# A change to a kernel

A Trainium2 kernel in Tile. Each change is traced through the code before it is run; then its result is given, and at the end why.

## The inputs

From the reference program:

~~~python
kernel_name = 'mk_cond_resid_d1_seqx_r4_d36b50'
def setup_inputs(seed: int=0):
    np.random.seed(seed)
    _w = jnp.asarray
    def _rec_inputs():
        import jax
        import jax.numpy as jnp
        _rk = jax.random.key(seed)
        x = -0.0005207 + 1.001 * jax.random.normal(jax.random.fold_in(_rk, 1), (8, 512, 256), jnp.float32)
        _lenS = 512 - jax.random.randint(jax.random.fold_in(_rk, 7), (8,), 0, max(1, 512 // 4) + 1, jnp.int32)
        _lenS2 = 512 - jax.random.randint(jax.random.fold_in(_rk, 8), (8,), 0, max(1, 512 // 4) + 1, jnp.int32)
        fside_Bx8_0 = jax.random.uniform(jax.random.fold_in(_rk, 11), (8, 8), jnp.float32, 0.0, 0.556406)
        condB_sharedgateprob = jax.random.uniform(jax.random.fold_in(_rk, 12), (8,), jnp.float32, 0.0, 0.794948)
        return (x, fside_Bx8_0, condB_sharedgateprob)
    x, fside_Bx8_0, condB_sharedgateprob = _rec_inputs()
    def _L0_cond_setup():
        import jax, jax.numpy as jnp
        import numpy as np
        E, B, S, D, F = (8, 2, 256, 256, 1024)
        key = jax.random.key(seed)
        ks = jax.random.split(key, 9)
        sc_d = 1.0 / np.sqrt(D)
        sc_f = 1.0 / np.sqrt(F)
        hidden_states = jax.random.normal(ks[0], (B, S, D), dtype=jnp.float32)
        gating_probs = jax.nn.softmax(jax.random.normal(ks[1], (B, E), dtype=jnp.float32), axis=-1)
        shared_gate_prob = jax.nn.sigmoid(jax.random.normal(ks[2], (B, 1), dtype=jnp.float32))
        Wg = jax.random.normal(ks[3], (E, D, F), dtype=jnp.float32) * sc_d
        Wu = jax.random.normal(ks[4], (E, D, F), dtype=jnp.float32) * sc_d
        Wd = jax.random.normal(ks[5], (E, F, D), dtype=jnp.float32) * sc_f
        Sg = jax.random.normal(ks[6], (D, F), dtype=jnp.float32) * sc_d
        Su = jax.random.normal(ks[7], (D, F), dtype=jnp.float32) * sc_d
        Sd = jax.random.normal(ks[8], (F, D), dtype=jnp.float32) * sc_f
        return {'hidden_states': hidden_states, 'gating_probs': gating_probs, 'shared_gate_prob': shared_gate_prob, 'Wg': Wg, 'Wu': Wu, 'Wd': Wd, 'Sg': Sg, 'Su': Su, 'Sd': Sd}
    _L0_cond_all = _L0_cond_setup()
    _L0_cond_in = {k: v for k, v in _L0_cond_all.items() if k in ('Wg', 'Wu', 'Wd', 'Sg', 'Su', 'Sd')}
    del _L0_cond_all
    return {'x': x, 'fside_Bx8_0': fside_Bx8_0, 'condB_sharedgateprob': condB_sharedgateprob, 'L0_cond_Wg': _L0_cond_in['Wg'], 'L0_cond_Wu': _L0_cond_in['Wu'], 'L0_cond_Wd': _L0_cond_in['Wd'], 'L0_cond_Sg': _L0_cond_in['Sg'], 'L0_cond_Su': _L0_cond_in['Su'], 'L0_cond_Sd': _L0_cond_in['Sd']}
~~~

## The kernel

This version passes the check below. Parts that the changes do not touch are left out, as marked.

~~~python
# ... lines 1 to 5 stand in the diff
from concourse.bass import ts
from concourse.masks import make_identity
from concourse._compat import with_exitstack
F32 = mybir.dt.float32
# ... lines 10 to 15 stand in the diff
    tc: tile.TileContext,
    x: bass.AP,
    gates: bass.AP,
    shared_gate: bass.AP,
    Wg: bass.AP,
    Wu: bass.AP,
    Wd: bass.AP,
    Sg: bass.AP,
    Su: bass.AP,
    Sd: bass.AP,
# ... lines 26 to 32 stand in the diff
    HF = S // 2
# ... lines 34 to 39 stand in the diff
    def cof(r, s):
        return CI[r] + 0.5 * s
    def pick(t, a, b=None):
        if b is None:
            return t[:, a : a + 1]
        step = b - a
# ... lines 46 to 52 stand in the diff
    hpool = pool("h", 6)
    apool = pool("ap", 1)
    spool = pool("s", 3)
    dpool = pool("d", 3)
    xxpool = pool("xx", 3)
    vpool = pool("V", 2)
# ... lines 59 to 74 stand in the diff
            gt.rearrange("p b e -> p (b e)"),
            gates.rearrange("b e -> (b e)").partition_broadcast(P),
        )
        ac.dma_start(sgt, shared_gate.partition_broadcast(P))
    def make_coef():
        rest = const.tile([P, B], F32, name="rest")
        gp.tensor_scalar(rest, sgt, -1.0, 1.0, ALU.mult, ALU.add)
        for e in range(E):
            gp.tensor_tensor(coef[:, e, :], gt[:, :, e], rest, ALU.mult)
        gp.tensor_copy(coef[:, E, :], sgt)
    def weights(e):
        return (Wg[e], Wu[e], Wd[e]) if e < E else (Sg, Su, Sd)
    class Unit:
        pass
    units = []
    for h in range(NH):
        for e in range(NE):
            u = Unit()
            u.n, u.h, u.e = len(units), h, e
            u.opens, u.closes = e == 0, e == NE - 1
            u.name = f"{h}_{e}"
            u.x, u.hub, u.rows, u.cols, u.h_, u.X, u.Ud, u.Wd, u.V = {}, {}, {}, {}, {}, {}, {}, {}, {}
            u.chain = {}
# ... lines 98 to 115 stand in the diff
        sp.dma_start(rawd[:, i], w[i])
    def make_ad(u, i):
        c = CI[i]
        a, A = rawd[:, i, :, 0], rawd[:, i, :, 1]
        if c == 0.0:
            return
        if c not in (1.0, -1.0):
            tmp = fpool.tile([P, 2, P], F32, tag="tmp", name=f"ad{u.name}_{i}", bufs=1)
            ac.mul(tmp, a, c)
            a, c = tmp, 1.0
        gp.tensor_tensor(A, A, a, ALU.add if c == 1.0 else ALU.subtract)
    def d_forms(u, key):
        i, j = SPS[key]
        d = CI[i] - CI[j]
        U = dpool.tile([P, 2, P], F32, tag="ud", name=f"ud{u.name}_{key}")
        W = dpool.tile([P, 2, 2, P], F32, tag="wd", name=f"wd{u.name}_{key}")
        gp.tensor_tensor(U, rawd[:, i, :, 1], rawd[:, j, :, 1], ALU.subtract)
        a = [rawd[:, n, :, 0] for n in (i, j)]
        if d != 1.0:
            for n in range(2):
                ac.mul(W[:, n], a[n], d)
                a[n] = W[:, n]
        gp.tensor_tensor(W[:, 0], U, a[0], ALU.subtract)
        gp.tensor_tensor(W[:, 1], a[1], U, ALU.subtract)
        u.Ud[key], u.Wd[key] = U, W
    class Batch:
        def __init__(self, u, name):
            self.u, self.name = u, name
            key, kind = name[:-1], name[-1]
            self.key, self.kind = key, kind
            if kind == "s":
                r = int(key)
                self.pairs = (((r, 1), (r, 0)),)
            else:
                i, j = SPS[key]
                self.ij = i, j
                if kind == "a":
                    self.pairs = (((i, 0), (j, 0)), ((i, 1), (j, 1)))
                else:
                    self.pairs = (((i, 1), (j, 0)), ((i, 0), (j, 1)))
# ... lines 156 to 172 stand in the diff
                    ac.mul(W, a, b.d[0])
                    a = W
            else:
                for k in range(2):
                    ac.mul(W[:, k], a[:, k], b.d[k])
                a = W
            if n == 0:
                gp.tensor_tensor(W, b.U, a, ALU.subtract)
            else:
                gp.tensor_tensor(W, a, b.U, ALU.subtract)
    def half(t, s):
        return t[:, s * HF : (s + 1) * HF]
    def x_forms(b, v, bb, xt):
        if b.kind == "a":
            (i, _), (j, _) = b.pairs[0]
            ve.tensor_sub(v, xt[i][:, 0], xt[j][:, 0])
            if b.d[0] != 1.0:
                ac.mul(v, v, 1.0 / b.d[0])
            ve.tensor_add(bb[:, 0], v, xt[j][:, 1])
            gp.tensor_tensor(bb[:, 1], v, xt[i][:, 1], ALU.add)
            return
        for n in range(b.n):
            (i, si), (j, sj) = b.pairs[n]
            ve.tensor_sub(half(v, n), half(xt[i][:, 0], si), half(xt[j][:, 0], sj))
            if b.d[n] != 1.0:
                ac.mul(half(v, n), half(v, n), 1.0 / b.d[n])
            ve.tensor_add(half(bb[:, 0], n), half(v, n), half(xt[j][:, 1], sj))
            gp.tensor_tensor(half(bb[:, 1], n), half(v, n), half(xt[i][:, 1], si), ALU.add)
    def x_v(b):
        b.v = fpool.tile([P, S], F32, tag="v", name=f"v{b.full}")
        if (b.u.h, b.name) in xs:
            sp.dma_start(b.v[:, : b.n * HF], xs[b.u.h, b.name][:, 0])
    def x_b(b):
        b.b = fpool.tile([P, 2, S], F32, tag="b", name=f"b{b.full}")
        at = b.u.h, b.name
        if at in xs:
            sp.dma_start(b.b[:, :, : b.n * HF], xs[at][:, 1:3])
        else:
            x_forms(b, b.v, b.b, {r: xhub[0, r] for r in range(NI) if (0, r) in xhub})
            to = xs[at] = dram.tile([P, 3, b.n * HF], F32, tag=f"xs{at[0]}_{at[1]}", name=f"xs{at[0]}_{at[1]}")
            sp.dma_start(to[:, 0], b.v[:, : b.n * HF])
            sp.dma_start(to[:, 1:3], b.b[:, :, : b.n * HF])
    def new_bank(m, name):
        return ps_g.tile([P, S], F32, tag=f"g{m}", name=name)
    def two(t):
        return t.rearrange("p (s c) -> p s c", s=2)
    def cells(t, b, m, which):
        return t[:, :, which[0]] if b.kind == "s" else pick(t[:, m], *which)
    def seed(b, m):
        if b.kind == "s" and m == 0:
            return
        bank = b.bank1[m] = new_bank(m, f"c1_{b.full}_{m}")
        ac.copy(two(bank), cells(Pt, b, m, b.J))
        ve.tensor_sub(two(bank), two(bank), cells(Pt, b, m, b.I))
    def products(b, bank, w, rhs, m):
        for n in range(2):
            one = (w[:, 0, n], half(rhs, 0)) if b.kind == "s" else (w[:, n, m], half(rhs, n))
            pe.matmul(half(bank, n), *one, start=False, stop=True, skip_group_check=True)
    def R1(b, m):
        products(b, b.bank1[1 if b.kind == "s" else m], b.U, b.v, m)
    def open_other(b, m):
        if b.kind == "s" and m == 0:
            return
        bank = b.bank1[m]
        other = b.other[m] = new_bank(0 if b.kind == "s" else m, f"c0_{b.full}_{m}")
        ve.tensor_sub(two(other), cells(Dt, b, m, b.J), two(bank))
    def silu(b, key, at):
        b.sg[key] = spool.tile([P, S], F32, tag="sg", name=f"sg{b.full}{key}")
        ac.activation(b.sg[key][:, : at.shape[-1]], at, AF.Silu)
    def feature(b, key, to, up, row):
        u = b.u
        one = b.kind == "s"
        ve.scalar_tensor_tensor(
            to, half(b.sg[key], 0) if one else two(b.sg[key]),
            coef[:, u.e, NI * u.h + row : NI * u.h + row + 1],
            up if one else two(up), ALU.mult, ALU.mult,
        )
    def R2(b, m, n):
        u = b.u
        k = 1 if b.kind == "s" else m
        bank = b.bank1[k] if n else b.other[k]
        products(b, bank, b.W[:, n], b.b[:, n], m)
        if n == 1:
            ve.tensor_add(two(bank), two(bank), cells(Dt, b, m, b.I))
        if b.kind == "s":
            row = int(b.key)
            silu(b, n, half(bank, 0))
            feature(b, n, sums[:, u.rows[row], 2 - n], half(bank, 1), row)
# ... lines 261 to 264 left out
        if (b.key, n) not in u.h_:
            u.h_[b.key, n] = hpool.tile([P, 4, HF], F32, tag="h", name=f"h{n}_{b.full}")
        slots = (0, 3) if b.kind == "a" else (2, 1) if n == 0 else (1, 2)
        feature(b, n, pick(u.h_[b.key, n], *slots), bank, b.ij[1 - n])
        if n == 1 and b.kind == "b":
            jobs.extend((u, what, G[0] + DELAY[b.key], job) for what, job in make_sums(u, b.key))
    class Hub:
        def __init__(self, u, r):
            self.u, self.r = u, r
            self.bank, self.sg = {}, {}
            self.full = f"{u.name}_{r}"
            self.kind, self.n = "h", 2
    def x_hub(hub):
        at = hub.u.h, hub.r
        if hub.u.n > 1:
            xhub[at] = xpool.tile([P, 2, S], F32, tag="x", name=f"x{hub.full}")
            sp.dma_start(xhub[at], xd[at])
        hub.x = xhub[at]
    def P_step(hub, m):
        r = hub.r
# ... lines 285 to 291 stand in the diff
    def Q_step(hub, m):
# ... lines 293 to 299 stand in the diff
            silu(hub, "d", bank)
        else:
            u.rows[r] = free_sums.pop(0)
            feature(hub, "d", pick(sums[:, u.rows[r]], 0, 3), bank, r)
        ac.copy(Dt[:, m, 2 * r : 2 * r + 2], two(bank))
    acc = {}
    jobs = []
    def tile_of(key):
        acc[key] = apool.tile([P, S], F32, tag=f"acc{key[0]}{key[1]}", name=f"acc{key[0]}{key[1]}_{key[2]}")
        return acc[key]
    def put(key, bank, s):
        if key not in acc:
            if s == 1.0:
                ac.copy(tile_of(key), bank)
            else:
                ac.mul(tile_of(key), bank, s)
        elif s == 1.0:
            ve.tensor_add(acc[key], bank, acc[key])
        elif s == -1.0:
            ve.tensor_sub(acc[key], acc[key], bank)
        else:
            ve.scalar_tensor_tensor(acc[key], bank, s, acc[key], ALU.mult, ALU.add)
    def flush(u, n):
        while any(job[0] is u and n in job[1] for job in jobs):
            jobs.pop(0)[-1]()
    def make_X(u, key):
        for g in range(2):
            X = u.X[key, g] = xxpool.tile([P, 2, HF], F32, tag="xx", name=f"X{key}{g}_{u.name}")
            ve.tensor_sub(X, group(u.h_[key, 1], g), group(u.h_[key, 0], g))
    vd = {}
    def v_tile(u, key):
        v = vpool.tile([P, S], F32, tag="V", name=f"V{key}_{u.name}")
        if not u.opens:
            sp.dma_start(v, vd[key])
        return v
    def add_V(u, key, v, bank):
        if u.closes:
            return ve.tensor_add(bank, bank, v)
        if u.opens:
# ... lines 339 to 346 stand in the diff
    BY_DMA = ("12", "13", "23")
    def make_sums(u, key):
        i, j = SPS[key]
        h0, h1 = u.h_[key, 0], u.h_[key, 1]
        if key in BY_DMA:
            def both(n, l, t):
                gp.dma_start(
                    pick(sums, n, l), t.unsqueeze(1).to_broadcast([P, 2, 4, HF]), accum_op=ALU.add
                )
            for (n, l, t) in ((i, j, h0), (j, i, h1)):
                yield (("p", n), ("q", l)), partial(both, u.rows[n], u.cols[l], t)
            return
        todo = [("q", j, h0), ("q", i, h1), ("p", i, h0), ("p", j, h1)]
        todo.sort(key=lambda job: (job[1], job[0] == "p"))
        for what, n, t in todo:
            if what == "p":
                to = at = u.rows[n]
            elif n in u.cols:
                to = at = u.cols[n]
            else:
                to, at = free_sums.pop(0), u.rows[n]
                u.cols[n] = to
            yield ((what, n),), partial(add, sums[:, to], sums[:, at], t)
    def group(t, g):
        return t[:, 2 * g : 2 * g + 2]
    def d_stage(u, what, key, k):
        if what in "rts":
            i, j = SPS[key]
            d = CI[i] - CI[j]
            if what == "r":
                u.chain[key] = ps_o.tile([P, S], F32, tag=f"po{k}", name=f"ch{key}_{u.name}")
# ... lines 378 to 390 left out
            if what == "r":
                put(("B", j, u.h), bank, 1.0)
                make_X(u, key)
                u.V[key] = v_tile(u, key)
            elif what == "t":
                put(("B", i, u.h), bank, -1.0)
            else:
                add_V(u, key, u.V[key], bank)
            if what == "s" and u.closes:
                put(("b", i, u.h), bank, 1.0 / d)
                put(("b", j, u.h), bank, -1.0 / d)
                put(("B", i, u.h), bank, 1.0)
                done.add((u.h, key))
        else:
            i = key
            flush(u, (what, i))
            bank = ps_o.tile([P, S], F32, tag=f"po{k}", name=f"{what}{i}_{u.name}")
            name = ("b" if what == "p" else "B"), i, u.h
            full = name in acc and what == "p"
            if full:
                ac.copy(bank, acc[name])
            at = u.rows[i] if what == "p" else u.cols[i]
            for g in range(2):
                pe.matmul(
                    two(bank), rawd[:, i, g, 0 if what == "p" else 1], group(sums[:, at], g),
# ... lines 416 to 419 left out
            if full:
                ac.copy(acc[name], bank)
            else:
                put(name, bank, 1.0)
            free_sums.append(at)
            if u.closes:
                done.add((u.h, what, i))
        if u.closes:
            for n in range(NI):
                need = {(u.h, "p", n), (u.h, "q", n)} | {(u.h, k) for k, v in SPS.items() if n in v}
                if need <= done and (u.h, n) not in closed:
                    closed.add((u.h, n))
                    close_row(u.h, n)
        yield
    done, closed = set(), set()
    def residual(u, r):
        xt = u.hubs[r].x
        b, Bt = acc["b", r, u.h], acc["B", r, u.h]
        ve.tensor_add(b, b, xt[:, 0])
        if CI[r] != 0.0:
            ve.scalar_tensor_tensor(Bt, xt[:, 0], CI[r], Bt, ALU.mult, ALU.add)
        for s in range(2):
            c = cof(r, s)
            if c != 0.0:
                ve.scalar_tensor_tensor(half(b, s), half(xt[:, 1], s), c, half(b, s), ALU.mult, ALU.add)
            ve.scalar_tensor_tensor(
# ... lines 446 to 477 left out
    def turn_rows(r):
        xt = xhub[0, r] = xpool.tile([P, 2, S], F32, tag="x", name=f"x0_{r}")
        for k in (1, 0):
            pt = ps_o.tile([P, S], F32, tag=f"po{k}", name=f"pt{r}_{k}")
            at = pt.rearrange("d (l t h) -> d t h l", l=4, h=32)
# ... lines 483 to 487 left out
            for s in range(2):
# ... lines 489 to 491 left out
                else:
                    ve.scalar_tensor_tensor(
                        half(xt[:, 0], s), half(xt[:, 1], s), -c, half(pt, s), ALU.mult, ALU.add
                    )
        xd[0, r] = dram.tile([P, 2, S], F32, tag=f"xd0_{r}", name=f"xd0_{r}")
        sp.dma_start(xd[0, r], xt)
    BATCHES = [k + c for k in SPS for c in "ab"] + [f"{r}s" for r in range(NI)]
    def prepare(h):
        for r in range(NI):
            to = xd[h, r] = dram.tile([P, 2, S], F32, tag=f"xd{h}_{r}", name=f"xd{h}_{r}")
            rows = xpool.tile([P, 2, S], F32, tag="x", name=f"xin{h}_{r}")
            at = x[NI * h + r].rearrange("(c r t) d -> r t c d", r=32, t=NT)
            for k in (1, 0):
                for q in range(4):
                    sp.dma_start(
                        rows[ts(q, 32), k].rearrange("r (t c d) -> r t c d", t=NT, d=32),
                        at[:, :, :, ts(4 * k + q, 32)],
# ... lines 509 to 511 left out
            both = xpool.tile([P, 2, S], F32, tag="x", name=f"xt{h}_{r}")
            ve.transpose(both[:, 1], rows[:, 1])
            yield
            ve.transpose(both[:, 0], rows[:, 0])
            for s in range(2):
                c = cof(r, s)
                if c != 0.0:
                    y = half(both[:, 0], s)
                    ve.scalar_tensor_tensor(y, half(both[:, 1], s), -c, y, ALU.mult, ALU.add)
            yield
            sp.dma_start(to, both)
            yield
        for name in BATCHES:
            b = Batch(units[NE * h], name)
            to = dram.tile([P, 3, b.n * HF], F32, tag=f"xs{h}_{name}", name=f"xs{h}_{name}")
            at = {}
            for n in sorted({p[0] for q in b.pairs for p in q}):
                at[n] = xpool.tile([P, 2, S], F32, tag="x", name=f"xf{h}_{name}_{n}")
                sp.dma_start(at[n], xd[h, n])
            yield
            yield
            for n in range(b.n):
                (i, si), (j, sj) = b.pairs[n]
                v = half(at[j][:, 0], sj)
                b0, b1 = half(at[j][:, 1], sj), half(at[i][:, 1], si)
                ve.tensor_sub(v, half(at[i][:, 0], si), v)
                ac.mul(v, v, 1.0 / b.d[n])
                ve.tensor_add(b0, b0, v)
                ve.tensor_add(b1, b1, v)
                for k, t in enumerate((v, b0, b1)):
                    sp.dma_start(half(to[:, k], n), t)
# ... lines 543 to 545 left out
    def touch_banks():
        zero = const.tile([P, P], mybir.dt.bfloat16, name="zero")
        ve.memset(zero, 0.0)
        warm = const.tile([P, 1], F32, name="warm")
        ac.activation(warm, ident[:, 0:1], AF.Silu)
        for pl, tag, n in ((ps_g, "g0", 3), (ps_g, "g1", 3), (ps_o, "po0", 1), (ps_o, "po1", 1)):
            for k in range(n):
                bank = pl.tile([P, S], F32, tag=tag, name=f"touch{tag}{k}")
                pe.matmul(
                    bank.rearrange("p (n f) -> p n f", f=P), zero,
                    zero.unsqueeze(1).to_broadcast([P, S // P, P]), start=True, stop=True,
                )
    SEQ = "01a 01b h2 02a 2s 02b 12a h3 12b 3s 03a 03b 13a h0' 13b 0s' 23a h1' 23b 1s'".split()
    items = []
    def item(u, what):
        if what[0] == "h":
            hub = Hub(u, int(what[1]))
            u.hubs[hub.r] = hub
            items.append(hub)
        else:
            items.append(Batch(u, what))
    for u in units:
        u.hubs = {}
    for what in ("h0", "0s", "h1", "1s"):
        item(units[0], what)
    for u in units:
        u.first = len(items)
        for what in SEQ:
            if what[-1] == "'":
                if u.n + 1 < len(units):
                    item(units[u.n + 1], what[:-1])
            else:
                item(u, what)
    EVEN = "r23' t23' s23' r01 t01 s01 r02 t02 s02 r03 t03 s03 q0".split()
    ODD = "p1' q1' p2' q2' p3' q3' r12 t12 s12 p0 r13 t13 s13".split()
    PERIOD = 100.0
    stages = []
    for u in units + [None]:
        n = len(units) if u is None else u.n
        for k in range(26):
            what = (EVEN, ODD)[k % 2][k // 2]
            v = n - 1 if what[-1] == "'" else n
            if 0 <= v < len(units) and (u is not None or what[-1] == "'"):
                stages.append((n, k, units[v], what[0], what[1:].rstrip("'")))
    base = {}
    G = [0]
# ... lines 592 to 599 stand in the diff
    LEAD = 2
    def d_events(n, k, u, what, key):
        if what == "r":
            i, j = SPS[key]
            if key == "01":
                load = (0, 1)
            else:
                load = {"02": (2,), "03": (3,)}.get(key, ())
            for i in load:
                make_ad(u, i)
            d_forms(u, key)
    dpos = [0]
    lpos = [0]
    def run_d(limit):
        while True:
            if not running:
                if not queue or queue[0][0] not in base or place(queue[0][0], queue[0][1], 0) > limit:
                    return
                n, k, u, what, key = queue.pop(0)
                running.append((d_stage(u, what, key, k % 2), n, k))
                next(running[0][0])
                continue
            gen, n, k = running[0]
            if place(n, k, 1) > limit:
                return
            next(gen)
            running.pop()
    AHEAD = {"01": 4}
    def ahead_d(limit):
        while lpos[0] < len(stages):
            n, k, u, what, key = stages[lpos[0]]
            if n not in base or place(n, k, 0) - AHEAD.get(key, 8) > limit:
# ... lines 632 to 635 left out
    for u in units:
        for i, k in ((0, 0), (1, 4), (2, 8), (3, 12)):
            loads.append((u.n, k, u, i))
    cpos = [0]
    def load_ahead(limit):
        while cpos[0] < len(loads):
            n, k, u, i = loads[cpos[0]]
            if n not in base or place(n, k, 0) > limit:
                return
            load_d(u, i)
            cpos[0] += 1
    prep = [None, 0]
    next_job = [0]
    TURN_AT = {0: 1, 4: 2, 5: 3}
    def tick():
# ... lines 651 to 656 stand in the diff
            jobs.pop(0)[-1]()
            next_job[0] = g + 1.5
        if prep[0] is not None and g >= prep[1]:
            next(prep[0], None)
            prep[1] = g + 6
    def begin(k):
        it = items[k]
        for u in units:
            if u.first == k:
                base[u.n] = G[0]
                if u.n == 1:
# ... lines 668 to 689 stand in the diff
        it = items[k]
        if it.kind == "h":
            P_step(it, m)
        elif it.kind != "s" or m == 1:
            R1(it, m)
        else:
            return
        tick()
    def seeded(b, m):
        if b is not None and b.kind != "h":
            seed(b, m)
    def opened(b, m):
        if b is not None and b.kind != "h":
            open_other(b, m)
    load_raw(units[0], 0)
    load_gates()
    touch_banks()
    for r in range(NI):
# ... lines 708 to 713 stand in the diff
    x_hub(items[0])
    u_form(items[1])
    w_form(items[1])
    x_v(items[1])
    for m in range(2):
        P_step(items[0], m)
    for k, it in enumerate(items):
        begin(k)
        nxt, then = (items[k + n] if k + n < len(items) else None for n in (1, 2))
        if it.kind == "h":
            for m in range(2):
                Q_step(it, m)
                tick()
                if k == 0 and m == 0:
                    seeded(nxt, 1)
                pre(k + 1, m)
                opened(nxt, m)
# ... lines 731 to 733 left out
        else:
            one = it.kind == "s"
            for m in range(2):
                pre(k + 1, m)
                if nxt is not None and nxt.kind == "s":
                    opened(nxt, m)
                if one:
                    opened(nxt, m)
                    R2(it, 1, m)
                    seeded(then, m)
                    tick()
                    continue
                R2(it, m, 0)
                seeded(then, m)
                tick()
                R2(it, m, 1)
                if nxt is not None and nxt.kind != "s":
                    opened(nxt, m)
                tick()
    base[len(units)] = G[0]
# ... lines 754 to 760 stand in the diff
    "condB_sharedgateprob",
    "L0_cond_Wg",
    "L0_cond_Wu",
    "L0_cond_Wd",
    "L0_cond_Sg",
    "L0_cond_Su",
    "L0_cond_Sd",
]
_OUTS = [((8, 512, 256), "float32")]
def kernel(**inputs):
    import numpy as _np
    import concourse.bacc as _bacc
    import concourse.tile as _tile
    from concourse import mybir as _mybir
    from concourse.bass_utils import run_bass_kernel_spmd as _run
    nc = _bacc.Bacc("TRN2", target_bir_lowering=False, num_devices=1)
    arrays, args = {}, []
    for name in _INS:
        a = _np.ascontiguousarray(inputs[name])
        arrays[f"in_{name}_dram"] = a
        args.append(nc.dram_tensor(f"in_{name}_dram", a.shape, _mybir.dt.from_np(a.dtype), kind="ExternalInput").ap())
    for i, (shape, dtype) in enumerate(_OUTS):
        dt = _mybir.dt.from_np(_np.dtype(dtype))
        args.append(nc.dram_tensor(f"out_{i}_dram", shape, dt, kind="ExternalOutput").ap())
    with _tile.TileContext(nc) as tc:
        kernel_body(tc, *args)
    r = _run(nc, [arrays], core_ids=[0])
    got = tuple(r.results[0][f"out_{i}_dram"] for i in range(len(_OUTS)))
    return got[0]
~~~

## The check

Each version is built for the chip and then run in the instruction-level simulator with its race detector on. The run must end, and the outputs must be finite and agree with the reference within bounds. A version can fail by a data race, a semaphore race, a deadlock, NaN or inf, wrong values, a read of memory that it has not written, or a refusal by the build. The simulator fills memory that was never written with NaN and refuses most reads of bytes that still belong to an earlier tile. Tile gives a tile its slot at its first write; tiles of one tag take their slots in the order in which the code first writes them, while other ready work may be reordered; a deadlock over slots is found when the kernel is built. The race detector takes semaphore waits and drains, with what follows from them, as order. Queue order serves between TensorE's matmuls and transposes, except in the row-tile case below; on another engine it does not order a compute instruction's write after an earlier compute instruction's read, whatever the distance. It also counts as data races, when nothing orders them, two engines on one PSUM bank and 32-partition quadrant, reads included; two matmuls from different row tiles of one tiling mode into one bank and quadrant; and two Pool instructions in which different Q7 cores both read or both write the same 16 partitions, the cores being counted from each operand's start partition. A wait on an engine's compute instruction covers its earlier compute instructions. Most reads of SBUF or PSUM bytes last written under another tensor's name are refused, padding included.

## Change 1, to the kernel above

~~~diff
--- before.py
+++ after.py
@@ -1,5 +1,8 @@
+import bisect
+import re
 from contextlib import ExitStack
 from functools import partial
+import numpy as np
 import concourse.bass as bass
 import concourse.tile as tile
 from concourse import mybir
@@ -10,6 +13,303 @@
 AF = mybir.ActivationFunctionType
 ALU = mybir.AluOpType
 PSUM = bass.MemoryType.PSUM
+class Buf:
+    def __init__(self, plan, pool, shape, dtype, name, tag=None, bufs=None, psum=False):
+        self.plan, self.pool, self.args = plan, pool, (shape, dtype)
+        self.kw = {"name": name, **({"tag": tag} if tag else {}), **({"bufs": bufs} if bufs else {})}
+        self.psum, self.name = psum, name
+        self.ring = None
+        if tag is not None and bufs:
+            self.ring = plan.rings.setdefault((id(pool), tag), Ring(bufs))
+        self.last, self.readers, self.ops = {}, {}, []
+        self.number = None
+        self.tile = None
+        n = 1
+        for k in shape[1:]:
+            n *= k
+        if psum:
+            at = np.zeros(n, np.int32)
+        else:
+            at = np.arange(n, dtype=np.int32) // 128
+        parts = 1 if psum else 4
+        at = at[None] + np.arange(parts, dtype=np.int32)[:, None] * (n // 128 + 1)
+        self.shadow = at.reshape([parts, *shape[1:]])
+    def real(self):
+        if self.tile is None:
+            self.tile = self.pool.tile(*self.args, **self.kw)
+        return self.tile
+class Ring:
+    def __init__(self, bufs):
+        self.bufs, self.tiles = bufs, []
+        self.next, self.free = 0, [0.0] * bufs
+class View:
+    def __init__(self, buf, shadow, steps):
+        self.buf, self.shadow, self.steps = buf, shadow, steps
+        self._cells = None
+    @property
+    def shape(self):
+        return (128, *self.shadow.shape[1:])
+    def __getitem__(self, at):
+        at = at if isinstance(at, tuple) else (at,)
+        at = tuple(slice(x.start, x.start + x.size) if isinstance(x, bass.DynSlice) else x for x in at)
+        first = at[0]
+        parts = self.buf.shadow.shape[0]
+        if first != slice(None):
+            first = slice(0, 1) if parts == 1 else slice(first.start // 32, -(-first.stop // 32))
+        return View(self.buf, self.shadow[(first, *at[1:])], [*self.steps, ("__getitem__", (at,), {})])
+    def _later(self, what, a, kw):
+        v = View(self.buf, self.shadow, [*self.steps, (what, a, kw)])
+        v._cells = self.cells()
+        return v
+    def rearrange(self, *a, **kw):
+        v = self._later("rearrange", a, kw)
+        left, right = (re.findall(r"\([^)]*\)|\w+", side) for side in a[0].split("->"))
+        names, sizes = [], []
+        for item, n in zip(left, self.shape):
+            parts = item.strip("()").split()
+            known = [kw.get(p) for p in parts]
+            rest = n
+            for x in known:
+                rest //= x or 1
+            names += parts
+            sizes += [rest if x is None else x for x in known]
+        sizes[0] = self.shadow.shape[0]
+        shadow = self.shadow.reshape(sizes)
+        if not any("(" in item for item in right):
+            v.shadow = shadow.transpose([names.index(n) for n in right])
+            v._cells = None
+        return v
+    def unsqueeze(self, *a):
+        return self._later("unsqueeze", a, {})
+    def to_broadcast(self, *a):
+        return self._later("to_broadcast", a, {})
+    def size(self):
+        n = 1
+        for k in self.shadow.shape[1:]:
+            n *= k
+        return n
+    def run(self):
+        n = 1
+        for k, step in zip(self.shadow.shape[:0:-1], self.shadow.strides[:0:-1]):
+            if step != 4 * n:
+                break
+            n *= k
+        return 4 * n
+    def cells(self):
+        if self._cells is None:
+            self._cells = np.unique(self.shadow).tolist()
+        return self._cells
+    def real(self):
+        t = self.buf.real()
+        for what, a, kw in self.steps:
+            t = getattr(t, what)(*a, **kw)
+        return t
+class Op:
+    __slots__ = (
+        "n", "engine", "took", "hold", "call", "before", "after", "allots", "bufs", "lock", "left",
+        "ready", "slack", "start", "end", "work",
+    )
+class Plan:
+    AFTER = {"DVE": 35.0, "ACT": 35.0, "POOL": 80.0, "PE": 55.0, "SP": 30.0}
+    def __init__(self):
+        self.ops, self.rings = [], {}
+    def pool(self, pool, psum=False, bufs=1):
+        return PlannedPool(self, pool, psum, bufs)
+    def add(self, engine, took, hold, call, writes, reads, lock=False, work=None):
+        op = Op()
+        op.n, op.engine, op.took, op.hold, op.call = len(self.ops), engine, took, hold, call
+        op.before, op.after, op.allots, op.bufs, op.lock, op.work = set(), [], [], set(), lock, work
+        for v, write in [(v, True) for v in writes] + [(v, False) for v in reads]:
+            buf = v.buf
+            op.bufs.add(buf)
+            if not buf.ops and buf.ring is not None:
+                ring = buf.ring
+                buf.number = len(ring.tiles)
+                ring.tiles.append(buf)
+                op.allots.append(buf)
+            for c in v.cells():
+                last = buf.last.get(c)
+                if last is not None:
+                    op.before.add(last)
+                if write:
+                    op.before.update(buf.readers.get(c, ()))
+        for v in reads:
+            for c in v.cells():
+                v.buf.readers.setdefault(c, []).append(op)
+        for v in writes:
+            for c in v.cells():
+                v.buf.last[c] = op
+                v.buf.readers[c] = []
+        op.before.discard(op)
+        for buf in op.bufs:
+            buf.ops.append(op)
+        for b in op.before:
+            b.after.append(op)
+        self.ops.append(op)
+        return op
+    def slacks(self):
+        t = 0.0
+        for op in self.ops:
+            if op.engine == "PE":
+                op.slack = t
+                t += op.hold
+            else:
+                op.slack = None
+        end = t + 20000.0
+        later = {}
+        for ring in self.rings.values():
+            for k in range(ring.bufs, len(ring.tiles)):
+                first = ring.tiles[k].ops[0]
+                for op in ring.tiles[k - ring.bufs].ops:
+                    if op is not first:
+                        later.setdefault(op.n, []).append(first)
+        for op in reversed(self.ops):
+            s = end if op.slack is None else op.slack
+            for nxt in op.after + later.get(op.n, []):
+                if nxt.n > op.n:
+                    s = min(s, nxt.slack - op.took - self.AFTER[nxt.engine])
+            op.slack = s
+    def order(self):
+        self.slacks()
+        engines = ("PE", "DVE", "ACT", "POOL", "SP")
+        free = dict.fromkeys(engines, 0.0)
+        waiting = {e: [] for e in engines}
+        accessed = {}
+        for op in self.ops:
+            op.left = len(op.before)
+            op.ready = 0.0
+            if not op.left:
+                waiting[op.engine].append(op)
+        for ring in self.rings.values():
+            for buf in ring.tiles:
+                accessed[buf] = len(buf.ops)
+        lock_free, lock_by = 0.0, None
+        rings = {True: 0.0, False: 0.0}
+        heavy = []
+        done = []
+        while len(done) < len(self.ops):
+            best = None
+            for e in engines:
+                found = None
+                could = []
+                for op in waiting[e]:
+                    t = max(op.ready, free[e])
+                    if op.allots:
+                        if any(buf.ring.next != buf.number or not buf.ring.free for buf in op.allots):
+                            continue
+                        t = max(t, *(buf.ring.free[0] for buf in op.allots))
+                    wait = op.lock and lock_by != e and lock_free > t
+                    could.append((lock_free if wait else t, wait, op))
+                if could:
+                    first = min(c[0] for c in could)
+                    found = min(
+                        (c for c in could if c[0] <= first + (1300.0 if c[1] else 1.0)),
+                        key=lambda c: (c[2].slack + 2 * (c[0] - first), c[2].n),
+                    )
+                if found is not None and (best is None or found[0] < best[0]):
+                    best = found
+            if best is None:
+                raise ValueError("the plan is stuck")
+            t, _, op = best
+            e = op.engine
+            waiting[e].remove(op)
+            op.start = t
+            for buf in op.allots:
+                buf.ring.free.pop(0)
+                buf.ring.next += 1
+            free[e] = t + op.hold
+            if op.work is not None:
+                own = op.work[1]
+                begin = max(t + (1000.0 if not own else 2200.0), rings[own])
+                if own:
+                    fin = begin + op.work[0] / 0.72
+                    heavy.append((begin, fin))
+                    del heavy[:-8]
+                    op.end = fin + 1500.0
+                else:
+                    left, at = op.work[0], begin
+                    for a, b in heavy:
+                        if b <= at or left <= 0:
+                            continue
+                        if at < a:
+                            d = min(left, a - at)
+                            left, at = left - d, at + d
+                        if left > 0:
+                            d = min(left, (b - at) * op.work[2])
+                            left, at = left - d, at + d / op.work[2]
+                    fin = at + left
+                    op.end = fin + 900.0
+                rings[own] = fin
+            else:
+                op.end = t + op.took
+            if op.lock:
+                lock_free, lock_by = t + op.hold, e
+            done.append(op)
+            for buf in op.bufs:
+                if buf in accessed:
+                    accessed[buf] -= 1
+                    if not accessed[buf]:
+                        bisect.insort(buf.ring.free, max(o.end for o in buf.ops) + 40.0)
+            for nxt in op.after:
+                nxt.left -= 1
+                if nxt.engine == e and op.work is None:
+                    at = t + op.hold if e == "PE" else op.end
+                else:
+                    at = op.end + self.AFTER[nxt.engine]
+                nxt.ready = max(nxt.ready, at)
+                if not nxt.left:
+                    waiting[nxt.engine].append(nxt)
+        return done
+class PlannedPool:
+    def __init__(self, plan, pool, psum, bufs):
+        self.plan, self.pool, self.psum, self.bufs = plan, pool, psum, bufs
+    def tile(self, shape, dtype, name, tag=None, bufs=None):
+        n = bufs or self.bufs
+        buf = Buf(self.plan, self.pool, list(shape), dtype, name, tag, n if tag else None, self.psum)
+        return View(buf, buf.shadow, [])
+class Engine:
+    PSUM = {"DVE": (160.0, 1.03, 83.0), "ACT": (164.0, 0.836, 94.0)}
+    SBUF = {"DVE": (141.0, 1.043, 83.0), "ACT": (191.0, 0.848, 94.0), "POOL": (186.0, 2.12, 44.0)}
+    def __init__(self, plan, name, real):
+        self._plan, self._name, self._real = plan, name, real
+    def __getattr__(self, what):
+        def called(*a, **kw):
+            views = [x for x in (*a, *kw.values()) if isinstance(x, View)]
+            out = a[0]
+            writes = [out] if isinstance(out, View) else []
+            reads = [v for v in views if v is not out]
+            def call():
+                r = [x.real() if isinstance(x, View) else x for x in a]
+                k = {n: x.real() if isinstance(x, View) else x for n, x in kw.items()}
+                return getattr(self._real, what)(*r, **k)
+            return self._note(what, call, out, writes, reads, kw)
+        return called
+    def _note(self, what, call, out, writes, reads, kw):
+        e = self._name
+        if what == "dma_start":
+            v = writes[0] if writes else reads[0]
+            run = min([kw.pop("run", 4096), *(x.run() for x in (*writes, *reads))])
+            size = v.size() * 512 * v.shadow.shape[0] / v.buf.shadow.shape[0]
+            run = max(32, min(4096, run))
+            one = {4096: 159.0, 2048: 84.0, 1024: 46.0, 512: 27.0}.get(run, max(9.0, run * 0.042))
+            heavy = "accum_op" in kw
+            if heavy:
+                one *= 2.06
+            work = size / run / 16 * one
+            hold = 1190.0 if e == "POOL" else 320.0 if run >= 1024 else 580.0
+            share = one / (one + 328.0)
+            return self._plan.add(e, 2500.0 + work, hold, call, writes, reads, False, (work, e == "POOL", share))
+        n = out.size()
+        if e == "PE":
+            if what == "transpose":
+                return self._plan.add(e, 275.0, 110.0, call, writes, reads)
+            n = 1.6667 * n
+            return self._plan.add(e, n + 165.0, n + 5.0, call, writes, reads)
+        psum = any(v.buf.psum for v in (*writes, *reads))
+        a, b, c = self.PSUM[e] if psum else self.SBUF[e]
+        took = a + b * n
+        lock = not psum and what not in ("transpose", "memset") and (e == "POOL" or len(reads) > 1)
+        return self._plan.add(e, took, took - c, call, writes, reads, lock)
 @with_exitstack
 def kernel_body(
     ctx: ExitStack,
@@ -26,7 +326,13 @@
     out: bass.AP,
 ):
     nc = tc.nc
-    gp, ve, ac, pe, sp = nc.gpsimd, nc.vector, nc.scalar, nc.tensor, nc.sync
+    plan = Plan()
+    gp, ve, ac, pe, sp = (
+        Engine(plan, name, real)
+        for name, real in (
+            ("POOL", nc.gpsimd), ("DVE", nc.vector), ("ACT", nc.scalar), ("PE", nc.tensor), ("SP", nc.sync)
+        )
+    )
     B, S, D = x.shape
     E, _, F = Wg.shape
     P = 128
@@ -34,6 +340,7 @@
     NT = S // P
     NE = E + 1
     NI = 4
+    NR = 5
     NH = B // NI
     CI = (0.0, 1.0, -1.0, 2.0)
     SPS = {"01": (1, 0), "02": (0, 2), "12": (1, 2), "03": (3, 0), "13": (3, 1), "23": (3, 2)}
@@ -46,7 +353,8 @@
         stop = b + (1 if step > 0 else -1)
         return t[:, a : (None if stop < 0 else stop) : step]
     def pool(name, bufs=1, **kw):
-        return ctx.enter_context(tc.tile_pool(name=name, bufs=bufs, **kw))
+        made = ctx.enter_context(tc.tile_pool(name=name, bufs=bufs, **kw))
+        return PlannedPool(plan, made, kw.get("space") == PSUM, bufs)
     const = pool("const")
     xpool = pool("x", 4)
     fpool = pool("f", 2)
@@ -59,16 +367,16 @@
     dram = pool("dram", 1, space=bass.MemoryType.DRAM)
     ps_g = pool("ps_g", 3, space=PSUM)
     ps_o = pool("ps_o", 1, space=PSUM)
-    ident = const.tile([P, P], F32, name="ident")
-    make_identity(nc, ident)
-    raw = const.tile([P, 8, 2, 2, P], F32, name="raw")
+    raw = const.tile([P, 2 * NR, 2, 2, P], F32, name="raw")
     rawd = const.tile([P, NI, 2, 2, P], F32, name="rawd")
     Pt = const.tile([P, 2, 8, HF], F32, name="Pt")
     Dt = const.tile([P, 2, 8, HF], F32, name="Dt")
     NCH = 9
     sums = const.tile([P, NCH, 4, HF], F32, name="sums")
+    ident = Dt[:, 1, 7, :P]
+    plan.add("POOL", 2000.0, 2000.0, lambda: make_identity(nc, ident.real()), [ident], [])
     coef = const.tile([P, NE, B], F32, name="coef")
-    gt = const.tile([P, B, E], F32, name="gt")
+    gt = Dt[:, 1, 6, : B * E].rearrange("p (b e) -> p b e", e=E)
     sgt = const.tile([P, B], F32, name="sgt")
     def load_gates():
         ac.dma_start(
@@ -98,18 +406,20 @@
             units.append(u)
     free_sums = list(range(NCH))
     xd, xs, xhub = {}, {}, {}
+    def slot(u, r, s=0):
+        return 2 * ((NI * u.n + r) % NR) + s
     def load_raw(u, r):
         for m in range(2):
             w = weights(u.e)[m].rearrange("(k p) (s r f) -> r s p k f", p=P, s=2, f=P)
             for s in range(2):
-                sp.dma_start(raw[:, 2 * r + s, m], w[r, s])
+                sp.dma_start(raw[:, slot(u, r, s), m], w[r, s])
     def make_at(u, r):
         tmp = fpool.tile([P, 2, 2, P], F32, tag="tmp", name=f"at{u.name}_{r}", bufs=1)
         for s in range(2):
             if cof(r, s) != 0.0:
-                ac.mul(tmp[:, s], raw[:, 2 * r + s, :, 0], cof(r, s))
+                ac.mul(tmp[:, s], raw[:, slot(u, r, s), :, 0], cof(r, s))
         s0 = 0 if cof(r, 0) != 0.0 else 1
-        A = raw[:, 2 * r + s0 : 2 * r + 2, :, 1]
+        A = raw[:, slot(u, r, s0) : slot(u, r, 2), :, 1]
         gp.tensor_tensor(A, A, tmp[:, s0:], ALU.add)
     def load_d(u, i):
         w = weights(u.e)[2].rearrange("(g i p) (o f) -> i p g o f", p=P, g=2, o=2)
@@ -156,17 +466,19 @@
             self.n = len(self.pairs)
             self.I = [2 * p[0][0] + p[0][1] for p in self.pairs]
             self.J = [2 * p[1][0] + p[1][1] for p in self.pairs]
+            self.rI = [slot(u, *p[0]) for p in self.pairs]
+            self.rJ = [slot(u, *p[1]) for p in self.pairs]
             self.d = [cof(*p[0]) - cof(*p[1]) for p in self.pairs]
             self.bank1, self.other, self.sg = {}, {}, {}
             self.full = f"{u.name}_{name}"
     def u_form(b):
         b.U = fpool.tile([P, 2, 2, P], F32, tag="u", name=f"u{b.full}")[:, : b.n]
         gp.tensor_tensor(
-            b.U, pick(raw, *b.I)[:, :, :, 1], pick(raw, *b.J)[:, :, :, 1], ALU.subtract
+            b.U, pick(raw, *b.rI)[:, :, :, 1], pick(raw, *b.rJ)[:, :, :, 1], ALU.subtract
         )
     def w_form(b):
         b.W = fpool.tile([P, 2, 2, 2, P], F32, tag="w", name=f"w{b.full}", bufs=3)
-        for n, what in enumerate((b.I, b.J)):
+        for n, what in enumerate((b.rI, b.rJ)):
             a, W = pick(raw, *what)[:, :, :, 0], b.W[:, n, : b.n]
             if b.d[0] == b.d[-1]:
                 if b.d[0] != 1.0:
@@ -285,7 +597,7 @@
         bank = hub.bank[m] = new_bank(m, f"cd_{hub.full}_{m}")
         for s in range(2):
             pe.matmul(
-                half(bank, s), raw[:, 2 * r + s, m, 0], half(hub.x[:, 0], s),
+                half(bank, s), raw[:, slot(hub.u, r, s), m, 0], half(hub.x[:, 0], s),
                 start=s == 0, stop=True, skip_group_check=True,
             )
         ac.copy(Pt[:, m, 2 * r : 2 * r + 2], two(bank))
@@ -293,7 +605,7 @@
         u, r, bank = hub.u, hub.r, hub.bank[m]
         for s in range(2):
             pe.matmul(
-                half(bank, s), raw[:, 2 * r + s, m, 1], half(hub.x[:, 1], s),
+                half(bank, s), raw[:, slot(u, r, s), m, 1], half(hub.x[:, 1], s),
                 start=False, stop=True, skip_group_check=True,
             )
         if m == 0:
@@ -339,8 +651,13 @@
             ac.copy(v, bank)
         else:
             ve.tensor_add(v, v, bank)
-        vd[key] = dram.tile([P, S], F32, tag=f"V{key}_{u.n % 2}", name=f"Vd{key}_{u.name}")
-        sp.dma_start(vd[key], v)
+        late.append((G[0] + 5, key, u, v))
+    late = []
+    def store_V(limit):
+        while late and late[0][0] <= limit:
+            _, key, u, v = late.pop(0)
+            vd[key] = dram.tile([P, S], F32, tag=f"V{key}_{u.n % 2}", name=f"Vd{key}_{u.name}")
+            sp.dma_start(vd[key], v)
     def add(to, a, b):
         gp.tensor_tensor(to, a, b, ALU.add)
     DELAY = {"01": 7, "02": 7, "12": 4, "03": 4, "13": 4, "23": 4}
@@ -592,8 +909,6 @@
     queue = []
     for n, k, u, what, key in stages:
         queue.append((n, k, u, what, key if what in "rts" else int(key)))
-    by_hand = ExitStack()
-    by_hand.enter_context(tc.manual_schedule(engines={mybir.EngineType.PE, mybir.EngineType.Pool}))
     running = []
     def place(n, k, half_):
         return base[n] + PERIOD / 26 * k + PERIOD / 52 * half_
@@ -651,6 +966,7 @@
         G[0] += 1
         g = G[0]
         load_ahead(g)
+        store_V(g)
         ahead_d(g)
         run_d(g)
         if jobs and g >= max(next_job[0], jobs[0][2]):
@@ -668,22 +984,23 @@
                     prep[0] = prepare(1)
         if k in TURN_AT:
             turn_rows(TURN_AT[k])
+        if k + 1 < len(items) and items[k + 1].kind == "h":
+            make_at(items[k + 1].u, items[k + 1].r)
         if k + 2 < len(items):
             nxt = items[k + 2]
             if nxt.kind == "h":
-                make_at(nxt.u, nxt.r)
                 x_hub(nxt)
             else:
                 u_form(nxt)
                 w_form(nxt)
                 x_v(nxt)
-                for key, r in (("03b", 0), ("13b", 1), ("23b", 2), ("23b", 3)):
-                    if nxt.name == key and nxt.u.n + 1 < len(units):
-                        load_raw(units[nxt.u.n + 1], r)
         if k + 1 < len(items):
             nxt = items[k + 1]
             if nxt.kind != "h":
                 x_b(nxt)
+                for key, n, r in (("03b", 1, 1), ("13b", 1, 2), ("23b", 1, 3), ("23b", 2, 0)):
+                    if nxt.name == key and nxt.u.n + n < len(units):
+                        load_raw(units[nxt.u.n + n], r)
     def pre(k, m):
         if k >= len(items):
             return
@@ -708,6 +1025,7 @@
         load_rows(r)
         if r:
             load_raw(units[0], r)
+    load_raw(units[1], 0)
     make_coef()
     turn_rows(0)
     make_at(units[0], 0)
@@ -754,7 +1072,10 @@
     end = G[0]
     while queue or running:
         tick()
-    by_hand.close()
+    T = mybir.EngineType
+    with tc.manual_schedule(engines={T.PE, T.Pool, T.DVE, T.Activation, T.SP}):
+        for op in plan.order():
+            op.call()
 _INS = [
     "x",
     "fside_Bx8_0",
~~~

### Trace

**Step 1, the diff in order.**
- Imports, then new classes `Buf`, `Ring`, `View`, `Op`, `Plan`, `PlannedPool`, `Engine`: calls are recorded, sorted, then issued.
- Engine aliases and `pool` become recorders; `NR = 5`.
- `raw` goes from 8 to 10 entries. `ident` moves to `Dt[:, 1, 7, :P]`, `gt` to `Dt[:, 1, 6, :64]`.
- `slot` maps a unit's row to a ring of five. `load_raw`, `make_at`, `rI`/`rJ`, `P_step`, `Q_step` use it.
- V stores are delayed by five ticks through `late`.
- The PE/Pool `by_hand` block goes. `make_at` moves to k+1. `load_raw` moves to the k+1 place with new (unit, row) pairs, and `load_raw(units[1], 0)` is added.
- Everything is issued under `manual_schedule` on five engines.

**Step 2, space.** Does `raw` at +4096 B still fit? Bytes per partition:
- const: raw 20480, rawd 8192, Pt 16384, Dt 16384, sums 36864, coef 288, sgt 32, rest 32, zero 256, warm 32 padded. Sum 98944.
- x: 4×4096 = 16384.
- f: tmp 2048, u 4096, w 12288, v 4096, b 8192 = 30720.
- h 24576, acc 8×2048 = 16384, sg 6144, ud+wd 9216, xx 6144, V 4096.

Total: 212608. The Trainium skill gives 224 KiB less 16 KiB of descriptor scratch, so about 208 KiB. It fits by about 200 B. The moved `ident` (512) and `gt` (256) would have broken it. A further tag in the left-out lines cannot be counted.

**Step 3, the raw ring.** Slot is (4n+r)%5. Unit 0 takes 0..3, and unit 1 row 0 takes 4, which is free at the start. Unit n+1 row r (r≥1) lands on unit n row r−1, and unit n+2 row 0 on (4n+8)%5 = (4n+3)%5, unit n row 3.
- `("03b", 1, 1)`: overwrites row 0. The last users of row 0 are `u_form`/`w_form` of 03b, recorded one `begin` earlier at k+2. Closed.
- `("13b", 1, 2)`: overwrites row 1, last used by 13b.
- `("23b", 1, 3)` and `("23b", 2, 0)`: overwrite rows 2 and 3, last used by 23b.

Middle trip, n=1: rows in 4,0,1,2; unit 2 row 0 went to 3 during unit 0's 23b; unit 2 row 1 goes to 4. Last trip: `nxt.u.n + n < len(units)` stops the loads. Arrival: h1' follows 03b by several items, and the next h2 and h3 come later still.

**Step 4, picks.** For kind b, `rI` is (2q+1, 2q): step −1, and at q=0 `stop` becomes None. `slot(u, r, 2)` gives 2q+2, an end bound within 10. Legal.

**Step 5, `make_at` later.** Could `u_form` read an A not yet adjusted? At k=5, items[6] is h2 and items[7] is 02a. The `make_at` block stands before `u_form(nxt)` in `begin`, and `pre(k + 1, m)` runs after `begin`. At k=1, h1 is adjusted before `u_form` of 1s. Item 0 keeps its explicit call. No row is adjusted twice.

**Step 6, ident and gt inside Dt.** `make_identity` writes cell 7 of m=1. It is read by `ident[:, 0:1]` and by the turns at k=0, 4, 5 plus the initial one. The first overwrite is `Q_step` of hub 3, m=1, item 11. `gt` is read by `make_coef` alone, before the loop. The bytes keep the name Dt. The shadow blocks (128 elements) of these cells record the later `ac.copy` as a write after those reads. Whether `close_row` uses `ident` stands in left-out lines; `prepare` uses `ve.transpose`, which needs none.

**Step 7, does the recorder keep every dependency?** `add` takes `last` for both kinds and `readers` for writes. An in-place `ac.mul(v, v, c)` drops the read, since `v is out`, but the write carries it. PSUM has one cell per bank, so `start=True` and `start=False` matmuls stay in order. Partition slices `ts(q, 32)` map to one of four rows, so all four DMAs precede the transpose. `rearrange("d (l t h) -> d t h l", l=4, h=32)` gives sizes 4, 4, 32. For `p b e -> p (b e)` the cells are kept. Accumulating DMAs are writes, hence ordered. Tile then sees conflicting accesses in the old relative order and draws its own waits.

**Step 8, can the plan stick, or Tile deadlock?** An op that opens tile k needs k earlier openings and at least k−bufs+1 tiles wholly done. Both conditions only become easier as more ops are done, so the greedy choice cannot block an order that exists. `free` gains an entry only after all ops of a tile are listed, so the emitted sequence is executable one by one with enough slots. A tile appearing twice in its opening op would be counted twice; none of the printed first writes also reads its own tile.

**Step 9, delayed V stores.** The "s" stage ends, then the store is recorded at `G[0] + 5`. The next unit reads `vd[key]` at its own "r", roughly 100 ticks after this unit's "r" and about 80 after the store. Does it starve `vpool` with 2 slots? The store depends on nothing opened later, so the slot frees. The DRAM tag alternates on `u.n % 2`, with the read in between. Closing units return before the append, so nothing remains owed at the end.

**Step 10, has_written.** Seeds by ACT need set bits. `touch_banks` opens three tiles per g tag first, and ring order keeps them first. A hub clears a bank but then writes both halves. The po tags have one buffer each, so their sequence of uses is unchanged. Choosing which physical slot each touch tile gets is Tile's matter; the printed lines show no change in the allocation sequence.

**Step 11, weighing.** No fault follows from the printed lines. The riskiest new access is the load over a raw row of the unit still running. It is closed by placing it at k+1, after the 03b/13b/23b forms were recorded, with `op.before.update(buf.readers...)` holding it. Remaining doubt: the margin of about 200 B, left-out uses of `ident`, and builder reactions to full manual order. The forecast is a pass.

Verdict before the run: it passes the check (chance of passing: 80 in 100).

### Result

The version deadlocked.

~~~text
DeadlockException: Deadlock detected!
Tile w0_0_03b_156 (needed by I-157, InstActivation from kernel.py::284) is waiting for a slot of tag 'w' of pool 'f' (bufs=3); all of that tag's slots are held by w0_0_01b_146, w0_0_02b_151, w0_0_0s_140.
Tile pt1_1_211 (needed by I-212, InstMatmult from kernel.py::284) is waiting for a slot of tag 'po1' of pool 'ps_o' (bufs=1); all of that tag's slots are held by pt0_1_180.
If the tiles on a line above must be live at the same time, raise bufs= for their tag or give some of them another tag.
  line 1106, in kernel: with _tile.TileContext(nc) as tc:
~~~

## Trying a fix

The message shows tag 'w' held by 0s, 01b and 02b while 03b waits; 1s and 01a, which `SEQ` and the leading items put before 01b, hold nothing. `Plan.add` puts a tile into `allots` only at its first recorded op. `w_form` records several `ac.mul` calls per b batch, each on other cells, so the later ones carry neither an edge to the opener nor a ring test. Once row 0 is loaded, `W[:, k]` for k=1 of 02b, or the n=1 pair of 01b and 03b, can be issued first, and `Buf.real` then creates the tile out of turn. A fourth tile meets `bufs=3`; ACT likely stalls there, with pt0_1's slot unreleased. A repair must put every op of a ring tile behind its opener. Doing so in `add` also covers v, b, x, h, wd and DRAM tiles with separate first writes.

~~~diff
--- before.py
+++ after.py
@@ -123,4 +123,6 @@
             buf = v.buf
             op.bufs.add(buf)
+            if buf.ring is not None and buf.ops:
+                op.before.add(buf.ops[0])
             if not buf.ops and buf.ring is not None:
                 ring = buf.ring
~~~

Each non-opening op now waits in the plan for `buf.ops[0]`, so creation follows `ring.next` and the count of `ring.free` is the count that Tile will see. The new edges point to earlier recorded ops only, so they form no cycle, and no space total changes. A plan that depended on the early writes could now raise "the plan is stuck". Faults that the early stop hid, such as a race or a use of `ident` in left-out lines, remain possible. Chance of passing: 77 in 100.

The patched version passed the check.

The pass bears out that later writes could be issued ahead of the op that carries `allots`. The patch cures the fault for the check; the patched version was not run on a chip. It adds more order than the slot count needs: the recorded first op must open each ring tile, so a multiply whose row has arrived waits in the plan for it. The try said that a repair must put every op behind its opener. That is one repair: the other place to mend is the slot test in `order`, made for whichever op comes first.

## Why change 1 failed

The rule that decides the case comes from the check's description: Tile gives a tile its slot at its first write, in the order in which the code writes the tiles. Under the recorder that order is the one in which `order()` issues ops, so the slot test must hold for whichever write is issued first, either because it is made there or because the tested op always comes first. Before the change, the tiles of a tag took their slots in the order in which the code first wrote them, and only PE and Pool were in a manual order, so ACT's instructions could still be reordered.

On a chip. The build stops while the instructions are being ordered, so no program exists and nothing reaches a chip.

The trace in hindsight. Step 8 went wrong. It said "An op that opens tile k needs k earlier openings" and that "the emitted sequence is executable one by one with enough slots". It assumed without checking that the op holding `allots` is also the first one issued. Step 7 had looked at how `add` builds `before`, from shared cells, and that was the reason to ask which tiles have several independent first writers. `w_form`, with its multiplies on `W[:, k]` for two values of n, was printed. Comparing row 0's early load with `rI` and `rJ` for 01b, 02b and 03b would have shown openings without a slot test. Step 11's "No fault follows from the printed lines" rested on Step 8 and fell with it.

Step 10's ring-order argument holds for PSUM for a narrower reason: a PSUM buffer has one shadow cell, so its writers are chained to the recorded first one. The space sum of 212608 B recounts correctly.

To carry over. When a kernel gains its own list scheduler with slot accounting, check that the slot test guards whichever op on a tile is issued first, especially for tiles whose parts are written by ops with no dependency between them.
